# A change to a kernel

A Trainium2 kernel in Tile. Each change is traced through the code before it is run; then its result is given, and at the end why.

## The inputs

The reference program's inputs, by name, type and shape:

~~~text
L0_attn_hidden_states: float32 [4, 1024, 256]
L0_attn_queries: float32 [4, 64, 256]
L0_attn_combiners: float32 [4, 256, 64]
L0_ffn_W1: float32 [8, 256, 1024]
L0_ffn_b1: float32 [8, 1024]
L0_ffn_W2: float32 [8, 1024, 256]
L0_ffn_b2: float32 [8, 256]
L0_ffn_Wr: float32 [256, 8]
L0_ffn_br: float32 [8]
L0_c: float32 [4, 256]
L0_wmod: float32 [256, 1536]
L1_attn_w0: float32 [256, 1024]
L1_attn_w1: float32 [1024, 256]
L1_attn_w2: float32 [256, 1024]
L1_ffn_router_w: float32 [8, 256]
L1_ffn_expert_weights: float32 [8, 256, 256]
L1_c: float32 [4, 256]
L1_wmod: float32 [256, 1536]
~~~

## The kernel

This version passes the check below. Parts that the changes do not touch are left out, as marked.

~~~python
from contextlib import ExitStack
import concourse.bass as bass
import concourse.tile as tile
from concourse import mybir
from concourse.masks import make_identity
from concourse._compat import with_exitstack
F32 = mybir.dt.float32
F16 = mybir.dt.float16
I32 = mybir.dt.int32
AF = mybir.ActivationFunctionType
ALU = mybir.AluOpType
AX = mybir.AxisListType
EngineType = mybir.EngineType
ORDERED = {EngineType.PE, EngineType.Activation, EngineType.DVE, EngineType.Pool}
PSUM = bass.MemoryType.PSUM
DRAM = bass.MemoryType.DRAM
P = 128
B, S, D = 4, 1024, 256
NC = S // P
KD = D // P
E = 8
H = 1024
# ... lines 23 to 25 left out
NEVER = float(1 << 20)
LATE = 11
SPARE = 3
# ... lines 29 to 34 stand in the diff
    LATENCY, PATIENCE, GRACE = 0.12, 0.4, 0.3
    def __init__(self, rings=(), **room):
        self.room, self.rings, self.pieces = room, rings, []
    def slot(self, kind):
        return [kind, 0, False]
    def __call__(self, engine, us, do, after=(), holds=(), rank=0.0, at=0.0, lag=0.0):
        for slot in holds:
# ... lines 42 to 44 left out
    def run(self):
        room = dict(self.room)
        ring = {kind: [] for kind in self.rings}
        begun, ended, free, held = {}, {}, {}, []
        left = sorted(range(len(self.pieces)), key=lambda i: (self.pieces[i][5], i))
        t = 0.0
        while left:
            for entry in sorted(held):
                if entry[0] <= t:
# ... lines 54 to 56 left out
                    if not slot[1] and slot[0] in ring:
                        slots = ring[slot[0]]
# ... lines 59 to 98 left out
            if left:
# ... lines 100 to 108 left out
                assert later, "pieces wait for each other"
# ... lines 110 to 136 left out
):
    nc = tc.nc
    const = ctx.enter_context(tc.tile_pool(name="const", bufs=1))
    small = ctx.enter_context(tc.tile_pool(name="small", bufs=2))
    dram = ctx.enter_context(tc.tile_pool(name="dram", bufs=1, space=DRAM))
    poolW = tc.tile_pool(name="poolW", bufs=1, side="right")
    pw = poolW.__enter__()
    ps_1 = ctx.enter_context(tc.tile_pool(name="ps_1", bufs=3, space=PSUM))
    ps_2 = ctx.enter_context(tc.tile_pool(name="ps_2", bufs=2, space=PSUM))
    ps_m = ctx.enter_context(tc.tile_pool(name="ps_m", bufs=3, space=PSUM))
    def psum(pool, shape, name):
        tag = {id(ps_1): "p1", id(ps_2): "p2", id(ps_m): "pm"}[id(pool)]
        t = pool.tile([P, 512], F32, tag=tag, name=name)
        n = 1
        for s in shape[1:]:
            n *= s
        v = t[: shape[0], :n]
        if len(shape) == 3:
            v = v.rearrange("p (a b) -> p a b", b=shape[2])
        return v
# ... lines 157 to 186 left out
    for b in range(B):
# ... lines 188 to 193 left out
        if b == 1:
# ... lines 195 to 199 left out
                (rw_sb[:, :, :E], rwT),
            ):
# ... lines 202 to 208 stand in the diff
    nc.gpsimd.memset(ones, 1.0)
    rank = const.tile([P, E], F32, name="rank")
    for e in range(E):
        nc.gpsimd.memset(rank[:, e : e + 1], float(E - e))
    ones16 = const.tile([P, P], F16, name="ones16")
    nc.gpsimd.memset(ones16, 1.0)
    upto16 = const.tile([P, P], F16, name="upto16")
    past16 = const.tile([P, P], F16, name="past16")
    for dst, sign, op in ((upto16, 1, ALU.is_ge), (past16, -1, ALU.is_gt)):
        nc.gpsimd.affine_select(
# ... lines 219 to 222 left out
            base=0,
# ... lines 224 to 226 left out
    def iota(name, pattern, shape, base=0, mult=0, mask=None, pool=const):
        i = pa.tile(shape, I32, name=f"{name}_i", bufs=1)
        nc.gpsimd.iota(i, pattern=pattern, base=base, channel_multiplier=mult)
        if mask is not None:
            nc.vector.tensor_scalar(i, i, mask, None, ALU.bitwise_and)
        f = pool.tile(shape, F32, name=name, bufs=1)
# ... lines 233 to 238 stand in the diff
    expert_p = iota("expert_p", [[0, 1]], [P, 1], mult=1, mask=E - 1)
    same = iota("same", [[1, P]], [P, P], base=P, mult=-1, mask=E - 1, pool=pa)
    same16 = const.tile([P, P], F16, name="same16")
    nc.vector.tensor_scalar(same16, same, 0.0, None, ALU.is_equal)
    below16 = const.tile([P, P], F16, name="below16")
    nc.gpsimd.affine_select(
# ... lines 245 to 248 left out
        base=0,
# ... lines 250 to 257 left out
    def mod_rows(sT, w, at, n):
        pr = psum(ps_2, [B, n], "pm_mod")
# ... lines 260 to 269 left out
        shape = [src.shape[0], src.shape[1]]
# ... lines 271 to 283 left out
    def gather(dst, table, index, bound=None):
        return nc.gpsimd.indirect_dma_start(
            out=dst,
            out_offset=None,
            in_=table,
            in_offset=bass.IndirectOffsetOnAxis(ap=index, axis=0),
            bounds_check=bound,
            oob_is_err=False,
        )
    def plain(i):
        return getattr(i, "ins", i)
    class Pairs:
        def __init__(self, pool, scratch, name, n):
            def t(shape, dt, what, of=pool):
                return of.tile(shape, dt, name=f"{name}_{what}", bufs=1)
            self.n, self.J, self.name = n, blocks_of(n), name
            self.part = min(n, P // E)
            self.halves = n // self.part
            self.K = self.part * E
# ... lines 303 to 310 stand in the diff
            self.more = t([P, self.halves, P + 1], F16, "more")
            nc.vector.memset(self.more[:, :, P : P + 1], 1.0)
            self.limit = t([P, self.halves, self.J], F32, "limit")
            self.nth = t([P, self.J], F32, "nth")
            self.both = t([P, n + 1, E], F16, "both")
# ... lines 316 to 318 left out
        def route(self, scratch, logits, bias, at, k, step=1):
            cut = slice(at, at + (k - 1) * step + 1, step)
            one = self.one[:, :, cut, :]
            shape = [P, k, E]
            def t(tag):
                return scratch.tile(shape, F32, tag=f"r{k}_{tag}", name=f"r_{tag}", bufs=2)
# ... lines 325 to 330 left out
            for i in range(2):
                m = self.best[:, i, cut]
                nc.vector.tensor_reduce(m, left, AX.X, ALU.max)
                hit = t("hit")
                nc.vector.tensor_tensor(
                    hit, left, m.unsqueeze(2).to_broadcast(shape), ALU.is_equal
                )
# ... lines 338 to 344 stand in the diff
                )
                if i == 0:
                    rest = t("rest")
                    nc.vector.scalar_tensor_tensor(
                        rest, one[:, 0, :, :], -1e30, left, ALU.mult, ALU.add
                    )
                    left = rest
            both = self.both[:, at + 1 : at + (k - 1) * step + 2 : step, :]
            nc.vector.tensor_tensor(both, one[:, 0, :, :], one[:, 1, :, :], ALU.add)
        def turn(self, pool, h):
            at = h * self.part
            mine = self.both[:, at + 1 : at + self.part + 1, :]
# ... lines 357 to 370 left out
        def bases(self, pool):
            K = self.K
            pt = psum(pool, [K, self.halves], "pm_bases")
            for h in range(self.halves):
                for q in range(h + 1):
                    nc.tensor.matmul(
                        pt[:, h : h + 1],
                        lhsT=(below16 if q == h else same16)[:K, :K],
                        rhs=self.pairs[:K, q, :1],
                        start=(q == 0),
                        stop=(q == h),
                    )
# ... lines 383 to 417 stand in the diff
                nc.tensor.matmul(
                    self.pt,
                    lhsT=self.pairs[: self.K, h, :],
                    rhs=same16[: self.K, :E],
# ... lines 422 to 424 left out
        def staged(self, pool, scratch):
            def t(shape, what):
                return pool.tile(shape, F32, name=f"{self.name}_{what}", bufs=1)
# ... lines 428 to 432 left out
            R = 2 * E
# ... lines 434 to 439 left out
            self.which = scratch.tile([P, R], F32, name="g_which", bufs=1)
# ... lines 441 to 462 left out
            def t(shape, what, dt=F32):
                return scratch.tile(shape, dt, tag=f"g_{what}", name=f"g_{what}", bufs=1)
# ... lines 465 to 520 left out
            def t(shape, what, dt=F32):
                return scratch.tile(shape, dt, tag=f"g_{what}", name=f"g_{what}", bufs=1)
# ... lines 523 to 551 left out
            def t(what):
                return scratch.tile([P, J], F32, tag=f"g_{what}", name=f"g_{what}", bufs=1)
# ... lines 554 to 570 left out
        def list_weights(self, scratch):
            J, pb = self.J, self.pb
            def t(shape, what, dt=F32):
                return scratch.tile(shape, dt, tag=f"g_{what}", name=f"g_{what}", bufs=1)
# ... lines 575 to 578 left out
            nc.vector.tensor_scalar(
                wrow, expert[:, 2:], float(P), lane, ALU.mult, ALU.add
            )
            same = t([P, J], "same")
            nc.vector.tensor_tensor(same, expert[:, 2:], expert[:, :J], ALU.is_equal)
# ... lines 584 to 592 stand in the diff
                [P, self.halves, P], F16, tag="g_reached", name="g_reached", bufs=3
            )
            for h in range(self.halves):
                nc.vector.tensor_scalar(
                    reached[: self.K, h, :],
# ... lines 598 to 614 left out
        def find(self, scratch, pc, j):
# ... lines 616 to 626 left out
            nc.vector.scalar_tensor_tensor(
                self.row[:, j : j + 1], pc[:, P : P + 1], float(P), hits, ALU.mult, ALU.add
# ... lines 629 to 636 stand in the diff
            nc.vector.tensor_tensor(d, self.best[:, 0, :], self.best[:, 1, :], ALU.subtract)
# ... lines 638 to 693 stand in the diff
    gds, mds = [
# ... lines 695 to 697 left out
    for t in (*gds, *mds):
# ... lines 699 to 707 stand in the diff
    plan = Plan(p1=3, p2=2, pm=3, xn1=5, h1T=2, xn2=6, h2T=2, t1=1)
    PE, ACT, DVE, POOL = "PE", "ACT", "DVE", "POOL"
    tiles = {}
    def busy(us, cols=4 * P):
        pb = psum(ps_1, [P, 4 * P], "pm_busy")
# ... lines 713 to 716 left out
    def kept_busy(us, after, rank, at=0.0):
        ps = plan.slot("p1")
        return plan(PE, us, lambda: busy(us), after=after, holds=[ps], rank=rank, at=at)
    def mods_by_feature(which, column, at):
        ps = plan.slot("p1")
# ... lines 722 to 745 left out
        ps = plan.slot("p2")
        def mm():
            tiles["gate", i] = mod_rows(sT0, wm0, column * D, D)
# ... lines 749 to 752 left out
            lambda: gate_of(gate_rows[:, i, :], tiles["gate", i], pa),
# ... lines 754 to 757 left out
    def normalised(b, cs, key, slot, after, rank, at=0.0):
# ... lines 759 to 840 left out
                pb = tiles["pb", key, i] = psum(ps_m, [P, 2, D], "pm_b")
# ... lines 842 to 858 left out
    FIRSTS, SECONDS, SPLIT = [0.0, 1.27, 2.12, 2.24], [1.14, 3.78, 2.27, 3.07], 3
    def first_half(b, arrival):
        rank = FIRSTS[b]
        held = plan.slot("h1T")
        hT = buffer(("h1T", b), "h1T", [P, KD, NC, P])
        whole, slots = [], []
# ... lines 865 to 884 left out
        ps, gd, md = plan.slot("p1"), gds[b % 2], mds[b % 2]
# ... lines 886 to 913 left out
        before = [of_batch[b - 2]["t1"]] if b >= 2 else []
        d = plan(DVE, 0.6, diagonal, after=[*m, *before], holds=[ps], rank=rank - 0.3)
        ps, t1s = plan.slot("p1"), plan.slot("t1")
# ... lines 917 to 931 left out
        ps = plan.slot("p1")
# ... lines 933 to 951 left out
        before = of_batch[b - 2]["out"] if b >= 2 else []
# ... lines 953 to 961 left out
    def second_half(b):
        rank = SECONDS[b]
        hT, held, md = of_batch[b]["hT"], of_batch[b]["h1T"], mds[b % 2]
        outs, sums = [], {}
# ... lines 966 to 988 left out
        routed = [range(2)] if b != SPLIT else [range(1), range(1, 2)]
# ... lines 990 to 1019 left out
        for gs in routed:
# ... lines 1021 to 1024 left out
            d = plan(
                DVE,
                0.24 * 14 + 0.16 * 4 if k == NC else 0.22 * 14,
                route,
                after=[ready[g][0] for g in gs],
                holds=[ready[gs[-1]][1]],
                rank=rank - 0.2,
# ... lines 1032 to 1043 stand in the diff
                    )
                plan("SP", 4.0, store, after=back, holds=[slot], rank=rank)
    ps = plan.slot("p1")
    plan(PE, 6.5, lambda: busy(5.0), holds=[ps], at=0.5, rank=-5.0)
# ... lines 1048 to 1066 left out
        ps = plan.slot("p1")
# ... lines 1068 to 1081 left out
        ps = plan.slot("p2")
# ... lines 1083 to 1097 left out
        plan(ACT, 0.8, out_, after=[m], holds=[ps], rank=20.0)
    ps = plan.slot("p1")
# ... lines 1100 to 1110 left out
        after=[m2],
        holds=[ps2],
        rank=-0.9,
    )
    ps = plan.slot("p1")
# ... lines 1116 to 1119 left out
    for j in range(AHEAD):
        ps = plan.slot("p1")
# ... lines 1122 to 1127 left out
        first = -1.0 + 0.1 * j
        r = plan(DVE, 0.5, reach, after=[d], rank=first)
        m = plan(PE, 0.25, look, after=[r], holds=[ps], rank=first)
        plan(DVE, 0.6, find, after=[m], holds=[ps], rank=first)
# ... lines 1132 to 1135 left out
    l1 = ctx.enter_context(tc.tile_pool(name="l1", bufs=1))
# ... lines 1137 to 1140 left out
    SHA, SCA, GA, SHB, SCB, GB = range(6)
    mods1 = [l1.tile([P, B, D], F32, name=f"mod{i}") for i in range(6)]
    groups = [Pairs(l1, l1, "ga", 4 * B), Pairs(l1, l1, "gb", 3 * B)]
    mod_rows1 = dram.tile([B, 6, D], F32, name="mod_rows1")
# ... lines 1145 to 1154 stand in the diff
        pm=3,
        yg1=3,
# ... lines 1157 to 1161 left out
        hf=10,
        xg=4,
# ... lines 1164 to 1169 stand in the diff
        rx=2,
        hid=2,
    )
    RINGS = tuple(room1)
    SP = "SP"
    made = {}
    home = {"yg1": early, "h1": early, "hT1": early, "tiny": early}
    def buf(kind, shape):
        return (home[kind] if kind in home else late).tile(
            shape, F32, tag=kind, name=kind, bufs=room1[kind]
# ... lines 1180 to 1201 stand in the diff
                    nc.scalar.mul(t, t, g.w[:, 0, s : s + 1])
                else:
                    nc.scalar.activation(
                        t, t, AF.Identity, bias=bias[:, s : s + 1], scale=g.w[:, 0, s : s + 1]
                    )
            def second(b=b, s=s):
                t = made[key, c, b]
                nc.vector.scalar_tensor_tensor(
                    t[:, 0, :], t[:, 1, :], g.w[:, 1, s : s + 1], t[:, 0, :], ALU.mult, ALU.add
                )
# ... lines 1212 to 1220 stand in the diff
        slot, slotT = plan.slot(f"h{kind}"), plan.slot(f"hT{kind}")
        sh, sc = mods
        lns = {part[0]: plan.slot("ln") for part in parts}
        last, hs = [], []
        for part in parts:
# ... lines 1226 to 1302 left out
        ts = []
# ... lines 1304 to 1347 left out
    def rectified(j, hid, p1, m4):
        for i in range(4):
            m = 4 * m4 + i
            nc.scalar.activation(
# ... lines 1352 to 1354 left out
                bias=w1buf[j % 2][:, KD * H + m : KD * H + m + 1],
            )
    def values(j, hid):
        w2 = w2buf[j % 2]
        p2 = psum(ps_2, [P, D], "p2_y")
        for m in range(KH):
            nc.tensor.matmul(
                p2,
                lhsT=hid[:, m, :],
                rhs=w2[:, m * D : (m + 1) * D],
                start=(m == 0),
                stop=(m == KH - 1),
            )
        return p2
    def biased(j, p2):
# ... lines 1370 to 1377 stand in the diff
    for k in range(KD):
        loads += [(a[:, k, :], w[k * P : (k + 1) * P, :]) for a, w in ((a0, fw0), (a2, fw2))]
    for k in range(2):
        cut = slice(4 * k, 4 * k + 4)
        loads.append((a1[:, cut, :], fw1.rearrange("(k p) d -> p k d", p=P)[:, cut, :]))
    loads += [(mods1[i], mod_rows1[:, i, :].partition_broadcast(P)) for i in range(6)]
    loads += [
        (
            ew[:, e : e + 2, :, :].rearrange("p e k o -> p e (k o)"),
            ew_in[e * P : (e + 2) * P, :].rearrange("(e p) f -> p e f", p=P),
        )
# ... lines 1389 to 1412 stand in the diff
            reached = g0.reach(work, j + AHEAD)
            new = new_hidden()
# ... lines 1415 to 1423 stand in the diff
    of_block = {}
    def late_block(j):
        key = ("b", j)
        last, two = of_block.get(j - 1, {}), of_block.get(j - 2, {})
        at = float(j - turning)
        if j > turning:
            w1 = [
                plan(
# ... lines 1432 to 1436 left out
                    lag=4.5,
# ... lines 1438 to 1441 left out
        w2 = plan(
# ... lines 1443 to 1447 left out
            lag=4.5 if j < passed - 2 else 0.0,
# ... lines 1449 to 1468 left out
        rows = []
        if j + 2 < passed:
            rows = [
                plan(
# ... lines 1473 to 1477 left out
                    lag=1.5,
                )
            ]
            of_block["rows", j + 2] = rows
        ps, xTs, hids = plan.slot("pm"), plan.slot("xT"), plan.slot("hid")
        def turn():
# ... lines 1484 to 1492 stand in the diff
        hs, rs = [d, *w1], []
# ... lines 1494 to 1503 left out
        of_block[j] = {"t": [t], "hids": hids, "rs": [*rs, w2]}
    def late_values(j, hids, after):
        key = ("b", j)
        at = float(j - turning)
        p2, ys = plan.slot("p2"), plan.slot("y")
# ... lines 1509 to 1524 stand in the diff
        tc.mark_branch_hint_location("late", "LikelyTaken", [EngineType.PE])
        tc.add_manual_dep(
            nc.cur_bb.bb.instructions[-1],
            before.name,
            mybir.DependencyInfo(mybir.DependencyClass.NoSync, mybir.DependencyReason.DATA),
# ... lines 1530 to 1542 left out
    o = of_block[passed - 1]
    late_values(passed - 1, o["hids"], o["rs"])
    firsts = {}
    for c in range(FIRST // B):
        sums = combine(
# ... lines 1548 to 1560 stand in the diff
        )
    with ExitStack() as ordered:
        ordered.enter_context(tc.manual_schedule(engines=ORDERED | {EngineType.SP}))
        filled = nc.values_load(g0.filled[:1, :1], min_val=0, max_val=g0.J)
        plan.run()
    with tc.If(filled > passed, preferred_fallthrough_block=True, label="late"):
        for j in range(passed, g0.J):
            g0.find(work, g0.look(ps_m, g0.reach(work, j)), j)
            g0.fetch(xgbuf[j % 4], h_rows, j)
        for j in range(passed, g0.J):
            weights_in(j)
            weights_out(j)
            xT = rows_turned(turn_rows(j))
# ... lines 1574 to 1580 stand in the diff
    plan = Plan(rings=RINGS, **room1)
    home["tiny"] = late
    decays = {0: ones[:, :1]}
    ew_flat = ew.rearrange("p e k o -> p (e k o)")
    def fast(c, slot, slotT, ts, before):
        key = ("f", c)
        hids = []
        for m in range(KH):
# ... lines 1589 to 1628 left out
            hids.append((d, hf))
# ... lines 1630 to 1636 stand in the diff
                    if half == 0:
                        made[key, "p2", b] = psum(ps_2, [P, D], "p2_f")
                    for m in range(4 * half, 4 * half + 4):
                        nc.tensor.matmul(
                            made[key, "p2", b],
# ... lines 1642 to 1694 left out
        ps = plan.slot("pm")
# ... lines 1696 to 1709 left out
    def routed(g, c, at, slotT, ts, rank):
        key = ("m", c)
        ps = plan.slot("pm")
        last = []
        for half in range(2):
            def mm(half=half):
                if half == 0:
                    made[key, "pl"] = psum(ps_m, [P, B, ROUTER], "pm_l")
                for b in (2 * half, 2 * half + 1):
                    for k in range(KD):
                        nc.tensor.matmul(
                            made[key, "pl"][:, b, :],
                            lhsT=made["n2", c, "hT"][:, k, b, :],
                            rhs=rw_sb[:, k, :],
                            start=(k == 0),
                            stop=(k == KD - 1),
                        )
            last = [
                plan(PE, 0.95, mm, after=[*ts, *last], holds=[ps, slotT], rank=rank)
            ]
        def route():
            g.route(late, made[key, "pl"][:, :, :E], None, at, B)
        def exponents():
            x = made[key, "x"] = tiny([P, B, E + 1], "rx")
            best = g.best[:, :, at : at + B]
            nc.vector.tensor_tensor(
                x[:, :, :E],
                made[key, "pl"][:, :, :E],
                best[:, 0, :].unsqueeze(2).to_broadcast([P, B, E]),
                ALU.subtract,
            )
            nc.vector.tensor_tensor(
                x[:, :, E : E + 1],
                best[:, 1, :].unsqueeze(2),
                best[:, 0, :].unsqueeze(2),
                ALU.subtract,
            )
        def tanh():
            nc.scalar.activation(made[key, "x"], made[key, "x"], AF.Tanh, scale=0.5)
        rx = plan.slot("rx")
        d = plan(DVE, 2.9, route, after=last, holds=[ps], rank=rank - 0.1)
        x = plan(DVE, 0.4, exponents, after=[d], holds=[ps, rx], rank=rank - 0.05)
        x = plan(ACT, 0.3, tanh, after=[x], holds=[rx], rank=rank)
        return d, (x, rx)
    def shares(g, c, at, vb, x, rank):
        key = ("m", c)
# ... lines 1756 to 1778 left out
        return plan(DVE, 2.2, do, after=[x[0]], holds=[x[1]], rank=rank)
    def moved(us, after, rank, holds=(), lag=1.2):
        return plan("DMA", us, lambda: None, after=after, holds=holds, rank=rank, lag=lag)
    def closed(g, after, rank):
        key = g.name
        ps = plan.slot("pm")
        def turn():
# ... lines 1786 to 1793 stand in the diff
        )
        ps = plan.slot("pm")
        m = plan(PE, 0.15, lambda: g.total(ps_m), after=[t], holds=[ps], rank=rank)
        d = plan(DVE, 2.3, lambda: g.close(late), after=[m], holds=[ps], rank=rank)
        ps = plan.slot("pm")
        m = plan(PE, 0.15, bases, after=[t], holds=[ps], rank=rank)
        b = plan(
            ACT, 0.2, lambda: g.based(made[key, "bases"]), after=[m], holds=[ps], rank=rank
        )
        ps = plan.slot("pm")
# ... lines 1804 to 1822 stand in the diff
            made[key, "reached"] = g.reach(late, j)
        def count_():
            made[key, "counts"] = g.look(ps_m, made[key, "reached"])
# ... lines 1826 to 1828 left out
        f = plan(
            DVE,
            0.6,
            lambda: g.find(late, made[key, "counts"], j),
            after=[m],
            holds=[look],
            rank=rank - 0.4,
# ... lines 1836 to 1842 stand in the diff
                g.wrow[:1, j : j + 1], min_val=0, max_val=(E - 1) * KD * D
            )
            pt = made[key, "pt"] = psum(ps_m, [P, KD, P], "pm_x")
            for k in range(KD):
                nc.tensor.transpose(
                    pt[:, k, :], made[key, "xg"][:, k * P : (k + 1) * P], ident
                )
        def turned_():
            made[key, "xT"] = buf("xT", [P, KD, P])
# ... lines 1852 to 1857 stand in the diff
        def mm():
            made[key, "p2"] = psum(ps_2, [P, D], "p2_e")
# ... lines 1860 to 1867 left out
        def out_():
# ... lines 1869 to 1878 stand in the diff
        g = last_pairs
# ... lines 1880 to 1893 left out
        for b in range(B):
            last, st = [], plan.slot("step")
            for j in range(E // 2):
# ... lines 1897 to 1930 left out
                last = [
                    plan(
                        DVE,
                        0.95,
# ... lines 1935 to 1941 stand in the diff
                sum_, xs = made[key, "sum", b], x_sb[:, c, b, :]
                nc.vector.tensor_tensor(sum_, sum_, mods1[GB][:, b, :], ALU.mult)
                nc.vector.tensor_tensor(xs, xs, sum_, ALU.add)
            def store(b=b):
                nc.sync.dma_start(out[b, c * P : (c + 1) * P, :], x_sb[:, c, b, :])
            f = plan(DVE, 0.9, done, after=last, holds=[st], rank=rank + 0.1 * b)
# ... lines 1948 to 1960 stand in the diff
            plan("BEFORE", 0.0, lambda: None, holds=[slot, slotT], rank=-9.0)
        else:
            sums = combine(
# ... lines 1964 to 1970 stand in the diff
                gb0,
# ... lines 1972 to 1975 left out
            slot, slotT, hs, ts = normal(
                ("n1", c), c, "1", [[d] for d in sums], (SHA, SCA), c - 1.2, [range(B)]
            )
# ... lines 1979 to 2013 stand in the diff
                    base + span * j / g.J,
                )
                for j in range(g.J)
            ]
            for q in range(first, c + 1):
                done = combine(
# ... lines 2020 to 2032 stand in the diff
                        out[:, q * P : (q + 1) * P, :].rearrange("b p d -> p b d"),
                        x_sb[:, q, :, :],
                    )
                plan(SP, 0.1, store, after=done, rank=(6.4, 8.2)[which] + 0.2 * (q - first))
    with tc.manual_schedule(engines=ORDERED | {EngineType.SP}):
        plan.run()
def kernel(**inputs):
# ... lines 2040 to 2045 left out
    def rows(a):
# ... lines 2047 to 2076 left out
    given, args = {}, []
# ... lines 2078 to 2087 left out
~~~

## The check

Each version is built for the chip and then run in the instruction-level simulator with its race detector on. The run must end, and the outputs must be finite and agree with the reference within bounds. A version can fail by a data race, a semaphore race, a deadlock, NaN or inf, wrong values, a read of memory that it has not written, or a refusal by the build. The simulator fills memory that was never written with NaN and refuses most reads of bytes that still belong to an earlier tile. Tile gives a tile its slot at its first write; tiles of one tag take their slots in the order in which the code first writes them, while other ready work may be reordered; a deadlock over slots is found when the kernel is built. The race detector takes semaphore waits and drains, with what follows from them, as order. Queue order serves between TensorE's matmuls and transposes, except in the row-tile case below; on another engine it does not order a compute instruction's write after an earlier compute instruction's read, whatever the distance. It also counts as data races, when nothing orders them, two engines on one PSUM bank and 32-partition quadrant, reads included; two matmuls from different row tiles of one tiling mode into one bank and quadrant; and two Pool instructions in which different Q7 cores both read or both write the same 16 partitions, the cores being counted from each operand's start partition. A wait on an engine's compute instruction covers its earlier compute instructions. Most reads of SBUF or PSUM bytes last written under another tensor's name are refused, padding included.

## Change 1, to the kernel above

~~~diff
--- before.py
+++ after.py
@@ -29,6 +29,7 @@
 FIRST = 8
 ROUTER = 64
 AHEAD = 3
+DX = D + 2
 W1ROW = KD * H + KH
 W2ROW = KH * D + D
 class Plan:
@@ -202,7 +203,7 @@
                 nc.sync.dma_start(dst, src)
     w1buf = [pw.tile([P, W1ROW], F32, name=f"w1_{i}") for i in range(2)]
     w2buf = [pw.tile([P, W2ROW], F32, name=f"w2_{i}") for i in range(2)]
-    xgbuf = [pw.tile([P, D], F32, name=f"xg_{i}") for i in range(4)]
+    xgbuf = [pw.tile([P, DX], F32, name=f"xg_{i}") for i in range(4)]
     ident = const.tile([P, P], F32, name="ident")
     make_identity(nc, ident)
     ones = const.tile([P, P], F32, name="ones")
@@ -233,6 +234,7 @@
         nc.gpsimd.tensor_copy(f, i)
         return f
     lane = iota("lane", [[0, 1]], [P, 1], mult=1)
+    twice = iota("twice", [[2 * P, NC * B]], [P, NC * B], mult=2)
     count = iota("count", [[1, P]], [P, P])
     count16 = const.tile([P, P], F16, name="count16")
     nc.gpsimd.tensor_copy(count16, count)
@@ -303,8 +305,11 @@
             self.one = t([P, 2, n, E], F16, "one")
             self.best = t([P, 2, n], F32, "best")
             self.w = t([P, 2, n], F32, "w")
-            self.pos = t([P, 2, n], F32, "pos")
-            self.slot = t([P, 2, n], I32, "slot")
+            self.meta = t([P, n, 2], F32, "meta")
+            nc.vector.tensor_copy(self.meta[:, :, 1], twice[:, :n])
+            self.beyond = t([P, 2], F32, "beyond")
+            nc.vector.memset(self.beyond, float(2 * n * P))
+            self.code = t([P, self.J], F32, "code")
             self.row = t([P, self.J], I32, "row")
             self.wrow = t([P, self.J], I32, "wrow")
             self.start = t([P, E], F32, "start")
@@ -338,7 +343,12 @@
                 nc.vector.tensor_tensor(
                     hit, hit, rank.unsqueeze(1).to_broadcast(shape), ALU.mult
                 )
-                first = scratch.tile([P, k], F32, tag=f"r{k}_first", name="r_first", bufs=2)
+                if i == 0:
+                    first = self.meta[:, cut, 0]
+                else:
+                    first = scratch.tile(
+                        [P, k], F32, tag=f"r{k}_first", name="r_first", bufs=2
+                    )
                 nc.vector.tensor_reduce(first, hit, AX.X, ALU.max)
                 nc.vector.tensor_tensor(
                     one[:, i, :, :], hit, first.unsqueeze(2).to_broadcast(shape), ALU.is_equal
@@ -383,35 +393,6 @@
             return pt
         def based(self, pt):
             nc.scalar.copy(self.base[: self.K], pt)
-        def ranks(self, pool):
-            K, part = self.K, self.part
-            pr = psum(pool, [P, self.n, E], "pm_rank")
-            for h in range(self.halves):
-                cut = slice(h * part, (h + 1) * part)
-                nc.tensor.matmul(
-                    pr[:, cut, :],
-                    lhsT=upto16,
-                    rhs=self.both[:, h * part + 1 : (h + 1) * part + 1, :],
-                    start=True,
-                    stop=False,
-                )
-                for q in range(h + 1):
-                    nc.tensor.matmul(
-                        pr[:, cut, :],
-                        lhsT=self.pairs[:K, q, :],
-                        rhs=(below16 if q == h else same16)[:K, :K],
-                        start=False,
-                        stop=(q == h),
-                    )
-            return pr
-        def places(self, scratch, pr):
-            n = self.n
-            r = scratch.tile([P, 2 * n, E], F32, tag="g_mine", name="r_r", bufs=1)
-            r = r.rearrange("p (i k) e -> p i k e", i=2)
-            nc.vector.tensor_tensor(
-                r, self.one, pr.unsqueeze(1).to_broadcast([P, 2, n, E]), ALU.mult
-            )
-            nc.vector.tensor_reduce(self.pos, r, AX.X, ALU.add)
         def total(self, pool):
             self.pt = psum(pool, [P, E], "pm_total")
             for h in range(self.halves):
@@ -584,9 +565,15 @@
             nc.vector.scalar_tensor_tensor(
                 self.wrow, same, NEVER, wrow, ALU.mult, ALU.add
             )
+            nc.vector.tensor_scalar(
+                self.code, self.pb[:, 0, :], -1.0, float(E), ALU.mult, ALU.add
+            )
         def list_experts(self):
             nc.vector.tensor_scalar(
                 self.wrow, self.pb[:, 0, :], float(KD * D), None, ALU.mult
+            )
+            nc.vector.tensor_scalar(
+                self.code, self.pb[:, 0, :], -1.0, float(E), ALU.mult, ALU.add
             )
         def reach(self, scratch, j):
             reached = scratch.tile(
@@ -629,8 +616,30 @@
             )
         def fetch(self, dst, rows, j):
             gather(dst, rows, self.row[:, j : j + 1])
+        def aim(self, scratch, xg, j):
+            dest = scratch.tile([P, 1], I32, tag="g_dest", name="g_dest", bufs=8)
+            nc.vector.scalar_tensor_tensor(
+                dest,
+                xg[:, D : D + 1],
+                self.code[:, j : j + 1],
+                xg[:, D + 1 : D + 2],
+                ALU.not_equal,
+                ALU.add,
+            )
+            return dest
+        def put(self, table, dest, y):
+            return plain(
+                nc.gpsimd.indirect_dma_start(
+                    out=table,
+                    out_offset=bass.IndirectOffsetOnAxis(ap=dest, axis=0),
+                    in_=y,
+                    in_offset=None,
+                    bounds_check=2 * self.n * P - 1,
+                    oob_is_err=False,
+                )
+            )
         def weights(self, scratch):
-            n, up1, origin = self.n, self.up1, self.origin
+            n = self.n
             def t(shape, what, dt=F32):
                 return scratch.tile(shape, dt, tag=f"g_{what}", name=f"g_{what}", bufs=1)
             d = t([P, n], "d")
@@ -638,56 +647,24 @@
             nc.scalar.activation(d, d, AF.Tanh, scale=0.5)
             for i, sign in ((0, 0.5), (1, -0.5)):
                 nc.vector.tensor_scalar(self.w[:, i, :], d, sign, 0.5, ALU.mult, ALU.add)
-            start = t([P, E], "start1")
-            nc.vector.memset(start[:, E - 1 :], 0.0)
-            nc.vector.tensor_copy(start[:, : E - 1], origin[:, 1:E])
-            own = t([P, E], "own_n")
-            nc.vector.tensor_tensor(own, up1[:, 1:], up1[:, :E], ALU.subtract)
-            jump = t([P, E], "jump")
-            nc.vector.tensor_tensor(jump, origin[:, E:], start, ALU.subtract)
-            one = self.one.rearrange("p i n e -> p (i n) e")
-            of = []
-            for what, by in (("at", start), ("own", own), ("jump", jump)):
-                yield
-                mine = t([P, 2 * n, E], "mine")
-                nc.vector.tensor_tensor(
-                    mine, one, by.unsqueeze(1).to_broadcast([P, 2 * n, E]), ALU.mult
-                )
-                yield
-                r = t([P, 2 * n], f"of_{what}")
-                nc.vector.tensor_reduce(r, mine, AX.X, ALU.add)
-                of.append(r)
-            yield
-            at, own, jump = of
-            pos = self.pos.rearrange("p i n -> p (i n)")
-            nc.vector.scalar_tensor_tensor(own, own, float(P), pos, ALU.mult, ALU.is_lt)
-            nc.vector.tensor_tensor(own, own, jump, ALU.mult)
-            nc.vector.tensor_tensor(at, at, own, ALU.add)
-            nc.vector.tensor_scalar(at, at, float(P), -1.0, ALU.mult, ALU.add)
-            nc.vector.tensor_tensor(
-                self.slot.rearrange("p i n -> p (i n)"), at, pos, ALU.add
-            )
-        def slots(self, scratch):
-            n = self.n
-            def t(shape, what, dt=F32):
-                return scratch.tile(shape, dt, tag=f"g_{what}", name=f"g_{what}", bufs=1)
-            move = t([P, E], "move")
-            nc.vector.tensor_scalar(move, self.start, float(P), -1.0, ALU.mult, ALU.add)
-            mine = t([P, 2 * n, E], "mine")
-            nc.vector.tensor_tensor(
-                mine,
-                self.one.rearrange("p i n e -> p (i n) e"),
-                move.unsqueeze(1).to_broadcast([P, 2 * n, E]),
-                ALU.mult,
-            )
-            slot = t([P, 2 * n], "slotf")
-            nc.vector.tensor_reduce(slot, mine, AX.X, ALU.add)
-            nc.vector.tensor_tensor(
-                self.slot.rearrange("p i n -> p (i n)"),
-                slot,
-                self.pos.rearrange("p i n -> p (i n)"),
-                ALU.add,
-            )
+    puts = {}
+    def put(name, *args):
+        ins = groups_of[name].put(values_of[name], *args)
+        for others in (name, f"{name} read"):
+            tc.declare_no_dep(ins, group=others, reason="other places")
+        tc.add_to_no_dep_group(name, ins)
+        puts.setdefault(name, []).append(ins)
+    def behind(ins, those):
+        for before in those:
+            tc.add_manual_dep(
+                ins,
+                before.name,
+                mybir.DependencyInfo(
+                    mybir.DependencyClass.Sync, mybir.DependencyReason.DATA
+                ),
+                reason="every pair has its values",
+            )
+    groups_of, values_of = {}, {}
     modT = const.tile([P, 4, B, KD], F32, name="modT")
     gates0 = dram.tile([B, 2, D], F32, name="gates0")
     SA, CA, SB, CB = range(4)
@@ -699,9 +676,10 @@
         nc.gpsimd.memset(t, 0.0)
     g0 = Pairs(const, pa, "g0", NC * B)
     g0.staged(const, pa)
-    h_rows = dram.tile([B * S + 1, D], F32, name="h_rows")
+    h_rows = dram.tile([B * S + 1, DX], F32, name="h_rows")
     for k in range(KD):
         nc.sync.dma_start(h_rows[B * S :, k * P : (k + 1) * P], ones[:1, :])
+    nc.sync.dma_start(h_rows[B * S :, D:], g0.beyond[:1, :])
     sT0 = silu_of(0, c0)
     sT1 = silu_of(1, c1)
     gate_rows = pa.tile([B, 2, D], F32, name="gate_rows", bufs=1)
@@ -1032,12 +1010,21 @@
             )
             for g in gs:
                 of_batch["route", b, g] = d
+            def mark(k=k, at=at):
+                first = at - at % B
+                nc.sync.dma_start(
+                    h_rows[first * P : (first + k * B) * P, D:].rearrange(
+                        "(c b p) d -> b p c d", b=B, p=P
+                    )[at % B],
+                    g0.meta[:, at : at + (k - 1) * B + 1 : B, :],
+                )
+            plan("SP", 1.0, mark, after=[d], rank=rank)
             for g in gs:
                 back, slot, key = backs[g]
                 def store(g=g, key=key):
                     at = 4 * g * B * P
                     nc.sync.dma_start(
-                        h_rows[at : at + 4 * B * P, :].rearrange(
+                        h_rows[at : at + 4 * B * P, :D].rearrange(
                             "(c b p) d -> b p c d", b=B, p=P
                         )[b],
                         tiles["xn", key],
@@ -1145,10 +1132,8 @@
     early = ctx.enter_context(tc.tile_pool(name="early", bufs=1))
     poolF = tc.tile_pool(name="poolF", bufs=2, side="right")
     work = poolF.__enter__()
-    y0 = dram.tile([g0.J * P, D], F32, name="y0")
-    for j in range(g0.J - SPARE, g0.J):
-        for k in range(KD):
-            nc.sync.dma_start(y0[j * P : (j + 1) * P, k * P : (k + 1) * P], ones)
+    y0 = dram.tile([2 * B * S, D], F32, name="y0")
+    groups_of["g0"], values_of["g0"] = g0, y0
     room1 = dict(
         p1=3,
         p2=2,
@@ -1164,6 +1149,7 @@
         xT=3,
         y=3,
         reached=3,
+        dest=8,
         diff=2,
         step=2,
         ln=3,
@@ -1180,22 +1166,24 @@
         )
     def tiny(shape, tag, n=2, dt=F32):
         return home["tiny"].tile(shape, dt, tag=tag, name=tag, bufs=n)
-    def combine(key, c, kind, y, g, tile_of, bias, gate, after, rank, at=0.0):
+    def combine(key, c, kind, g, tile_of, bias, gate, after, rank, at=0.0, stage=None):
         done = []
         for b in range(B):
             s = tile_of(b)
             slot = plan.slot(kind)
-            got = []
-            for i in range(2):
-                def fetch(b=b, s=s, i=i):
-                    if i == 0:
-                        made[key, c, b] = buf(kind, [P, 2, D])
-                    gather(made[key, c, b][:, i, :], y, g.slot[:, i, s : s + 1])
-                got.append(
-                    plan(
-                        POOL, 1.28, fetch, after=after, holds=[slot], rank=rank, at=at, lag=1.5
+            def fetch(b=b, s=s):
+                t = made[key, c, b] = buf(kind, [P, 2, D])
+                y = values_of[g.name][2 * s * P : 2 * (s + 1) * P, :]
+                ins = plain(nc.sync.dma_start(t, y.rearrange("(p i) d -> p i d", i=2)))
+                if stage is not None:
+                    tc.declare_no_dep(
+                        ins, group=g.name, keep=puts[g.name][:stage], reason="other places"
                     )
-                )
+                    tc.add_to_no_dep_group(f"{g.name} read", ins)
+                behind(ins, puts[g.name][:stage])
+            got = plan(
+                SP, 0.1, fetch, after=after, holds=[slot], rank=rank, at=at, lag=2.7
+            )
             def first(b=b, s=s):
                 t = made[key, c, b][:, 0, :]
                 if bias is None:
@@ -1212,9 +1200,9 @@
                 nc.vector.tensor_tensor(t[:, 0, :], t[:, 0, :], gate[:, b, :], ALU.mult)
                 xs = x_sb[:, c, b, :]
                 nc.vector.tensor_tensor(xs, xs, t[:, 0, :], ALU.add)
-            a = plan(ACT, 0.45, first, after=[got[0]], holds=[slot], rank=rank)
+            a = plan(ACT, 0.6, first, after=[got], holds=[slot], rank=rank)
             done.append(
-                plan(DVE, 1.35, second, after=[got[1], a], holds=[slot], rank=rank + 0.01 * b)
+                plan(DVE, 1.35, second, after=[a], holds=[slot], rank=rank + 0.01 * b)
             )
         return done
     def normal(key, c, kind, after, mods, rank, parts):
@@ -1370,8 +1358,11 @@
         y = work.tile([P, D], F32, tag="y", name="y", bufs=3)
         nc.vector.tensor_tensor(y, p2, w2buf[j % 2][:, KH * D :], ALU.add)
         return y
-    def kept(j, y):
-        return plain(nc.sync.dma_start(y0[j * P : (j + 1) * P, :], y))
+    dests, ys0 = {}, {}
+    def aimed(j):
+        dests[j] = g0.aim(work, xgbuf[j % 4], j)
+    def kept(j):
+        put("g0", dests[j], ys0[j])
     def new_hidden():
         return work.tile([P, KH, P], F32, tag="hid", name="hid")
     loads = []
@@ -1389,24 +1380,24 @@
         for e in range(0, E, 2)
     ]
     turning, passed = g0.J - LATE, g0.J - SPARE
-    steps = g0.weights(work)
     def once(j):
-        if j == 3:
-            g0.places(work, g0.ranks(ps_m))
         if j in (4, 5):
             gate_of(rows1[:, 3 * j - 10, :], rows1[:, 3 * j - 10, :], work)
         if j == 5:
             nc.sync.dma_start(mod_rows1, rows1)
-        if j >= 6:
-            next(steps, None)
+        if j == 6:
+            g0.weights(work)
         if 8 <= j < 8 + len(loads):
             nc.sync.dma_start(*loads[j - 8])
     with tc.manual_schedule(engines=ORDERED | {EngineType.SP}):
         for j in range(2):
             g0.fetch(xgbuf[j], h_rows, j)
         xT, hid = rows_turned(turn_rows(0)), None
+        aimed(0)
         for j in range(turning):
             weights_in(j + 1)
+            if j > 1:
+                kept(j - 2)
             if j:
                 weights_out(j)
             g0.fetch(xgbuf[(j + 2) % 4], h_rows, j + 2)
@@ -1415,9 +1406,10 @@
             for m4 in range(2):
                 rectified(j, new, hidden(j, xT, m4), m4)
             xT = rows_turned(turn_rows(j + 1))
+            aimed(j + 1)
             g0.find(work, g0.look(ps_m, reached), j + AHEAD)
             if j:
-                kept(j - 1, biased(j - 1, values(j - 1, hid)))
+                ys0[j - 1] = biased(j - 1, values(j - 1, hid))
             hid = new
             once(j)
     plan = Plan(rings=RINGS, **room1)
@@ -1484,9 +1476,10 @@
             made[key, "pt"] = turn_rows(j)
         def turned_():
             made[key, "xT"] = rows_turned(made[key, "pt"])
+            aimed(j)
         if j > turning:
             t = plan(PE, 0.27, turn, after=of_block.get(("rows", j), []), holds=[ps], rank=at - 0.6)
-            d = plan(DVE, 0.45, turned_, after=[t], holds=[ps, xTs], rank=at - 0.6)
+            d = plan(DVE, 0.6, turned_, after=[t], holds=[ps, xTs], rank=at - 0.6)
         else:
             made[key, "xT"] = xT
             t = d = plan("BEFORE", 0.0, lambda: None, holds=[xTs], rank=-9.0)
@@ -1509,16 +1502,19 @@
         def mm():
             made[key, "p2"] = values(j, made[key, "hid"])
         def out_():
-            made[key, "y"] = biased(j, made[key, "p2"])
+            ys0[j] = biased(j, made[key, "p2"])
         if j == passed - 1:
             plan(PE, 0.05, expected, after=after, rank=at + 1.4)
         v = plan(PE, 3.55, mm, after=after, holds=[p2, hids], rank=at + 1.5)
         d = plan(DVE, 0.45, out_, after=[v], holds=[p2, ys], rank=at)
         of_block["kept", j] = plan(
-            SP, 0.1, lambda: kept(j, made[key, "y"]), after=[d], holds=[ys], rank=at, lag=2.2
+            POOL, 1.0, lambda: kept(j), after=[d], holds=[ys], rank=at, lag=2.2
         )
         return [d]
     made[("b", turning - 1), "hid"] = hid
+    of_block["kept", turning - 2] = plan(
+        POOL, 1.0, lambda: kept(turning - 2), at=0.4, rank=-2.0, lag=2.2
+    )
     def expected():
         ordered.close()
         before = [i for i in nc.cur_bb.bb.instructions if i.engine == EngineType.PE][-1]
@@ -1548,13 +1544,13 @@
             "c1",
             c,
             "yg1",
-            y0[: turning * P, :],
             g0,
             lambda b, c=c: c * B + b,
             None,
             gb0,
-            [of_block["kept", turning - 1]],
+            [of_block["kept", turning - 2], of_block["kept", turning - 1]],
             50.0 + c,
+            stage=turning,
         )
         firsts[c] = normal(
             ("n1", c), c, "1", [[d] for d in sums], (SHA, SCA), 50.0 + c, [range(B)]
@@ -1574,7 +1570,8 @@
             hid = new_hidden()
             for m4 in range(2):
                 rectified(j, hid, hidden(j, xT, m4), m4)
-            kept(j, biased(j, values(j, hid)))
+            aimed(j)
+            g0.put(y0, dests[j], biased(j, values(j, hid)))
     poolF.__exit__(None, None, None)
     poolW.__exit__(None, None, None)
     late = ctx.enter_context(tc.tile_pool(name="late", bufs=1, side="right"))
@@ -1630,7 +1627,7 @@
         sums, squares = [], []
         for b in range(B):
             ps = plan.slot("p2")
-            rank = c + 0.37 + 0.1 * b
+            rank = c + 0.5 + 0.1 * b
             last = []
             for half in range(2):
                 def mm(b=b, half=half):
@@ -1786,8 +1783,6 @@
             made[key, "turn"] = g.turn(ps_m, 0)
         def bases():
             made[key, "bases"] = g.bases(ps_m)
-        def ranks():
-            made[key, "ranks"] = g.ranks(ps_m)
         m = plan(PE, 0.3, turn, after=after, holds=[ps], rank=rank)
         t = plan(
             ACT, 0.7, lambda: g.turned(made[key, "turn"], 0), after=[m], holds=[ps], rank=rank
@@ -1804,19 +1799,8 @@
         m = plan(PE, 0.4, lambda: g.across(ps_m), after=[d], holds=[ps], rank=rank)
         e = plan(DVE, 0.2, g.list_experts, after=[m], holds=[ps], rank=rank)
         d = plan(DVE, 1.1, lambda: g.limits(late), after=[e, b], holds=[ps], rank=rank)
-        ps = plan.slot("pm")
-        m = plan(PE, 0.3, ranks, after=[t], holds=[ps], rank=rank + 0.3)
-        s = plan(
-            DVE,
-            0.8,
-            lambda: g.places(late, made[key, "ranks"]),
-            after=[m],
-            holds=[ps],
-            rank=rank + 0.3,
-        )
-        s = plan(DVE, 0.8, lambda: g.slots(late), after=[d, s], rank=rank + 0.5)
-        return d, e, s
-    def block(g, j, rows, y, lists, experts, stored, rank):
+        return d, e
+    def block(g, j, rows, lists, experts, stored, rank):
         key = (g.name, j)
         look = plan.slot("pm")
         def reach():
@@ -1836,7 +1820,7 @@
         )
         xg, ps, xTs = plan.slot("xg"), plan.slot("pm"), plan.slot("xT")
         def fetch():
-            made[key, "xg"] = buf("xg", [P, D])
+            made[key, "xg"] = buf("xg", [P, DX])
             g.fetch(made[key, "xg"], rows, j)
         def turn():
             made[key, "at"] = nc.tensor.value_load(
@@ -1852,6 +1836,10 @@
             nc.scalar.copy(made[key, "xT"], made[key, "pt"])
         f = plan(POOL, 1.28, fetch, after=[f, *stored], holds=[xg], rank=rank - 0.3)
         f = moved(0.5, [f], rank - 0.35, [xg], 1.0)
+        def aim():
+            made[key, "dest"] = g.aim(late, made[key, "xg"], j)
+        to = plan.slot("dest")
+        aimed = plan(DVE, 0.16, aim, after=[f, experts], holds=[xg, to], rank=rank - 0.2)
         m = plan(PE, 0.28, turn, after=[f, experts], holds=[xg, ps], rank=rank - 0.2)
         a = plan(ACT, 0.45, turned_, after=[m], holds=[ps, xTs], rank=rank - 0.2)
         p2, ys = plan.slot("p2"), plan.slot("y")
@@ -1869,10 +1857,10 @@
             made[key, "y"] = buf("y", [P, D])
             nc.scalar.copy(made[key, "y"], made[key, "p2"])
         def store():
-            nc.sync.dma_start(y[j * P : (j + 1) * P, :], made[key, "y"])
+            put(g.name, made[key, "dest"], made[key, "y"])
         m = plan(PE, 0.87, mm, after=[a], holds=[xTs, p2], rank=rank)
         a = plan(ACT, 0.45, out_, after=[m], holds=[p2, ys], rank=rank - 0.2)
-        s = plan(SP, 0.35, store, after=[a], holds=[ys], rank=rank - 0.2)
+        s = plan(POOL, 1.0, store, after=[a, aimed], holds=[ys, to], rank=rank - 0.2)
         return moved(0.5, [s], rank - 0.4, [ys], 1.6)
     def dense(c, slotT, ts, d, x, rank):
         key = ("d", c)
@@ -1935,7 +1923,7 @@
                         out_,
                         after=[m, x, *last],
                         holds=[ps, st],
-                        rank=rank + 0.1 * b + 0.02 * j - 0.5,
+                        rank=rank + 0.1 * b + 0.02 * j - 0.3,
                     )
                 ]
             def done(b=b):
@@ -1948,13 +1936,16 @@
             plan(SP, 0.1, store, after=[f], rank=rank)
     last_pairs = Pairs(l1, l1, "gc", B)
     lasts = {"decay": [], 0: [], 1: []}
-    y_of = [dram.tile([g.J * P, D], F32, name=f"{g.name}_y") for g in groups]
-    rows_of = [dram.tile([g.n * P + 1, D], F32, name=f"{g.name}_rows") for g in groups]
+    for g in groups:
+        groups_of[g.name] = g
+        values_of[g.name] = dram.tile([2 * g.n * P, D], F32, name=f"{g.name}_y")
+    rows_of = [dram.tile([g.n * P + 1, DX], F32, name=f"{g.name}_rows") for g in groups]
     vbs = [l1.tile([P, g.n], F32, name=f"{g.name}_vb") for g in groups]
     stored = {0: [], 1: []}
     for g, rows in zip(groups, rows_of):
         for k in range(KD):
             nc.sync.dma_start(rows[g.n * P :, k * P : (k + 1) * P], ones[:1, :])
+        nc.sync.dma_start(rows[g.n * P :, D:], g.beyond[:1, :])
     for c in range(NC):
         if c in firsts:
             slot, slotT, ts = plan.slot("h1"), plan.slot("hT1"), []
@@ -1964,7 +1955,6 @@
                 "c1",
                 c,
                 "yg1",
-                y0,
                 g0,
                 lambda b, c=c: c * B + b,
                 None,
@@ -1979,35 +1969,40 @@
         sums, decay = fast(c, slot, slotT, ts, lasts["decay"])
         lasts["decay"] = decay
         slot, slotT, hs, ts = normal(
-            ("n2", c), c, "2", [[d] for d in sums], (SHB, SCB), 7.65 if c == NC - 1 else c + 0.92, [range(B)]
+            ("n2", c), c, "2", [[d] for d in sums], (SHB, SCB), c + 1.1, [range(B)]
         )
         which = 0 if c < 4 else 1
         if c == NC - 1:
-            d, x = routed(last_pairs, c, 0, slotT, ts, 7.46)
-            dense(c, slotT, ts, d, x, 8.23)
+            d, x = routed(last_pairs, c, 0, slotT, ts, c + 1.1)
+            dense(c, slotT, ts, d, x, c + 1.2)
             continue
         g, first = groups[which], 4 * which
         at = (c - first) * B
-        d, x = routed(g, c, at, slotT, ts, c + 1.05)
+        d, x = routed(g, c, at, slotT, ts, c + 1.1)
         shares(g, c, at, vbs[which], x, c + 1.5)
         lasts[which].append(d)
         def store(c=c, at=at, which=which):
             nc.sync.dma_start(
-                rows_of[which][at * P : (at + B) * P, :].rearrange("(b p) d -> p b d", p=P),
+                rows_of[which][at * P : (at + B) * P, :D].rearrange("(b p) d -> p b d", p=P),
                 made["n2", c, "h"],
+            )
+        def mark(at=at, which=which, g=g):
+            nc.sync.dma_start(
+                rows_of[which][at * P : (at + B) * P, D:].rearrange("(b p) d -> p b d", p=P),
+                g.meta[:, at : at + B, :],
             )
         stored[which].append(
             plan(SP, 0.1, store, after=hs, holds=[slot], rank=c + 1.1, lag=3.5)
         )
+        stored[which].append(plan(SP, 0.1, mark, after=[d], rank=c + 1.1, lag=2.5))
         if c in (3, 6):
-            lists, experts, slots = closed(g, lasts[which], c + 0.97)
-            base, span = ([4.57, 1.5], [7.35, 0.66])[which]
+            lists, experts = closed(g, lasts[which], c + 0.9)
+            base, span = ((4.0, 2.2), (7.0, 0.9))[which]
             ys = [
                 block(
                     g,
                     j,
                     rows_of[which],
-                    y_of[which],
                     lists,
                     experts,
                     stored[which],
@@ -2020,13 +2015,12 @@
                     "c2",
                     q,
                     "yg2",
-                    y_of[which],
                     g,
                     lambda b, q=q, first=first: (q - first) * B + b,
                     vbs[which],
                     mods1[GB],
-                    [*ys, slots],
-                    (6.49, 7.89)[which] + 0.2 * (q - first),
+                    ys,
+                    (6.3, 8.2)[which] + 0.2 * (q - first),
                 )
                 def store(q=q):
                     nc.sync.dma_start(
~~~

### Trace

1. Hunks in order.
- `DX = D + 2` = 258; `xgbuf` widens to [P, 258].
- `twice` is a new iota [P, 32] in `const`.
- `Pairs` loses `pos` and `slot`, and gains `meta` [P, n, 2], `beyond` [P, 2] and `code` [P, J].
- `route` puts the first choice's `first` into `meta[:, cut, 0]`.
- `ranks`, `places`, `slots` and the tail of `weights` go. `code` is written in `list_weights` and `list_experts`.
- `aim` and `put` are new, with helpers `put` and `behind`.
- `h_rows` widens; `mark` stores `meta`; `store` is cut to `:D`.
- `y0` becomes [8192, 256], indexed by pair.
- `combine` uses one SP load for two Pool gathers.
- The main loop, late blocks, If body and group blocks scatter instead of storing.
- Ranks and durations shift; `dest=8` joins the rooms.

2. `twice`: pattern `[[2 * P, NC * B]]`, `mult=2` gives 256·s + 2·p. Slot 0, lane 0 gives 0; slot 1, lane 3 gives 262; slot 31, lane 127 gives 7936 + 254 = 8190. All are exact in fp32. The Pool engine writes it and `nc.vector.tensor_copy(self.meta[:, :, 1], twice[:, :n])` reads it; n is 32, 16, 12 or 4, within 32 columns. Closed.

3. Does `meta[:, :, 0]` hold the first expert's code? `hit` is equality times `rank`, with column e holding E − e, so the maximum is E − e for the lowest tied e. The following `is_equal` on that same `first` marks the same expert in `one[:, 0]`. For i = 1 a scratch tile is used, so the first choice is not overwritten. The view [P, k] takes `unsqueeze(2)` as `self.best[:, i, cut]` already does. Closed.

4. The arithmetic of `aim`: (xg[D] not_equal code) + xg[D+1], with `code` = 8 − expert. If the block's expert is the token's first choice the destination is 2·token, else 2·token + 1. A token's two experts differ, since `rest` subtracts 1e30 at the first choice. `combine` reads rows `2 * s * P : 2 * (s + 1) * P` as `(p i) d`, so lane p gets rows 2(sP+p) and 2(sP+p)+1, and `g.w[:, 0]`, `g.w[:, 1]` follow that order. They agree.

5. Padding lanes gather row n·P. For g0 both extra columns hold 2·32·128 = 8192, so the destination is 8193 against a bound of 8191, and it is dropped by `oob_is_err=False`. For ga it is 4097 against 4095, for gb 3073 against 3071. The extra columns of that row are written by `nc.sync.dma_start(h_rows[B * S :, D:], g0.beyond[:1, :])` and the like for `rows`. No unwritten byte is gathered there.

6. Are the other extra columns written before the first gather? In the first plan `mark` follows route piece `d`. For k = 8 and at = b, `first` = 0, rows 0 to 4095, view [b] is [P, 8, 2], and the source is `meta[:, b : b+29 : 4, :]`, also 8 columns. For a half, at = 16 + b gives rows 2048 to 4095 with k = 4. The assignment of `at` itself is in left-out lines. The gathers read the whole of `h_rows`, so Tile sees every store. For the groups, `stored[which]` includes the mark, placed after `d`. Closed on the printed lines.

7. Operand legality. `aim` is a VectorE operation with two SBUF inputs and a pointer scalar, all starting at partition 0, which avoids the quadrant hang the Trainium skill describes for VectorE. The int32 output holds whole numbers. The scatter is issued from gpsimd, as the skill's DMA page requires for an indirect transfer. That page also demands unique destinations within one DMA: a block has one expert, and a token occurs once under an expert, so valid destinations are distinct; dropped ones write nothing. The `combine` load is plain and belongs on sync.

8. Main loop. j = 0: no put; j = 1: `ys0[0]` is set; j = 2: `kept(0)`, and so on. The last trip, j = turning − 1, issues `kept(turning - 3)` and sets `ys0[turning - 2]`. The plan then holds `kept(turning - 2)` and `late_values(turning - 1, …)`. Each block is put once. `y` has 3 slots; the tile of block j+3 needs the put of block j, which is issued on Pool long before. `dest` has 8 slots and lives about three blocks. No cycle over slots is visible.

9. Ordering of puts and reads of `y0`. Puts are excused from each other and from `"g0 read"`. Destinations are unique across blocks, so no two puts share bytes. The early combine keeps `puts["g0"][:turning]` and waits on each through `behind` with Sync edges; its plan piece follows `kept` for turning − 2 and turning − 1, so the list has those entries. The previous version already limited this stage's reads to `y0[: turning * P, :]`, so the pairs of c = 0 and 1 lie in those blocks, and later puts touch other rows. Late combines have no exemption and wait for all puts; the If body uses `g0.put` directly, with ordinary tracking. The semaphores come from Tile.

10. Is `xgbuf` rewritten before `aimed` reads it? In the straight loop, `aimed(j + 1)` is traced at trip j, and the buffer is refilled at trip j + 3. In `late_block` the refill `rows` for j + 2 overwrites the buffer of j − 2, now also read by `aimed(j)` inside `turned_`. The record is `"t": [t]`, the PE piece only, and the refill's `after` is left out. If it names only `t`, the traced order of the refill and the DVE piece rests on the plan's times: `turned_` has rank at − 0.6 and the longer 0.6 us, while the refill serves a block four later. If DVE were busy with a rank-50 filler at that moment, the refill could be traced first, giving wrong destinations. This stays a possible fault, not a proved one. In `block` each block fetches into an `xg` tile of its own, so this hazard does not arise there; `aimed` has `holds=[xg, to]`.

11. `weights` now has no `yield`, so `g0.weights(work)` at j = 6 runs directly, and `steps` has no printed caller. The local `aimed` in `block` shadows the helper only there. `values_of` and `groups_of` for ga and gb are filled before the chunk loop. Waits that went with `slots` are replaced by `ys`; `closed` returns two values and is unpacked into two.

12. `code` in `list_weights` reads `self.pb[:, 0, :]`, the field `list_experts` uses as the expert number. For the staged g0 its content comes from unseen lines, though `limits` is scheduled on the same held PSUM slot for the groups. Growth of SBUF is tens of bytes per tile, so no sum is needed.

13. Weighing. The index algebra, padding, uniqueness and waits agree. The riskiest new access is the early `y0` load beside later puts, closed by `behind(ins, puts[g.name][:stage])` with distinct rows. The remaining doubt is step 10. The forecast is a pass, with moderate confidence.

Verdict before the run: it passes the check (chance of passing: 62 in 100).

### Result

The version passed the check.

## Why change 1 passed

A near version deadlocked:

~~~text
DeadlockException: Deadlock detected!
Tile g_dest_9665 (needed by I-9666, InstTensorScalarPtr from kernel.py::621) is waiting for a slot of tag 'g_dest' (without tag= or offset=, a tile's tag is its name) of pool 'late' (bufs=6); all of that tag's slots are held by g_dest_9447, g_dest_9455, g_dest_9470, g_dest_9489, g_dest_9598, g_dest_9661.
If the tiles on a line above must be live at the same time, raise bufs= for their tag or give some of them another tag.
  line 2074, in kernel: with tile.TileContext(nc) as tc:
~~~

From that version to this one (the hunks that bear on the fault; 2 others are left out):

~~~diff
--- before.py
+++ after.py
@@ -618,5 +618,5 @@
             gather(dst, rows, self.row[:, j : j + 1])
         def aim(self, scratch, xg, j):
-            dest = scratch.tile([P, 1], I32, tag="g_dest", name="g_dest", bufs=6)
+            dest = scratch.tile([P, 1], I32, tag="g_dest", name="g_dest", bufs=8)
             nc.vector.scalar_tensor_tensor(
                 dest,
@@ -1150,4 +1150,5 @@
         y=3,
         reached=3,
+        dest=8,
         diff=2,
         step=2,
@@ -1836,5 +1839,6 @@
         def aim():
             made[key, "dest"] = g.aim(late, made[key, "xg"], j)
-        aimed = plan(DVE, 0.16, aim, after=[f, experts], holds=[xg], rank=rank - 0.2)
+        to = plan.slot("dest")
+        aimed = plan(DVE, 0.16, aim, after=[f, experts], holds=[xg, to], rank=rank - 0.2)
         m = plan(PE, 0.28, turn, after=[f, experts], holds=[xg, ps], rank=rank - 0.2)
         a = plan(ACT, 0.45, turned_, after=[m], holds=[ps, xTs], rank=rank - 0.2)
@@ -1857,5 +1861,5 @@
         m = plan(PE, 0.87, mm, after=[a], holds=[xTs, p2], rank=rank)
         a = plan(ACT, 0.45, out_, after=[m], holds=[p2, ys], rank=rank - 0.2)
-        s = plan(POOL, 1.0, store, after=[a, aimed], holds=[ys], rank=rank - 0.2)
+        s = plan(POOL, 1.0, store, after=[a, aimed], holds=[ys, to], rank=rank - 0.2)
         return moved(0.5, [s], rank - 0.4, [ys], 1.6)
     def dense(c, slotT, ts, d, x, rank):
~~~

The change gives each group block a `g_dest` tile that lives from `aim` on DVE to the scatter on Pool, past the transpose, matmuls and ACT copy. `with tc.manual_schedule` fixes the engine order from the plan, so a plan with more blocks between aim and store than there are tiles can deadlock: a put that would free a tile may stand behind work ordered after the waiting aim.

`to = plan.slot("dest")`, held by `aimed` and by the store (`holds=[ys, to]`), with `dest=8` in `room1` and `bufs=8` in `aim`, keeps that count. The plan and the pool then agree on eight.

The near version had `bufs=6`, no `dest` room and no `to`. From aim to store its printed pieces held only `xg`, `xT`, `y` and the PSUM slots. With 4 + 3 + 3 of the first three, more than six blocks could be between aim and store. Its message names `g_dest_9665`, needed by I-9666 and waiting in pool `late`, with all six slots held. Likely a put that would free one stood behind work ordered after that DVE instruction; the message does not print that chain.

The deciding rule, from the message and the check, is that a tile needs a free slot of its tag at its first write. No run of bufs of 8 without the hold, or of the hold with six, is shown.

On a chip. No chip run of this version is shown, and a pass in the simulator leaves that open.

The trace in hindsight. The forecast was right. Steps 4, 5 and 9 carried it: destinations, dropped padding, and the early load behind its puts.

Step 12 is false in "Growth of SBUF is tens of bytes per tile": `twice` alone adds 32 × 4 = 128 bytes per partition.

Step 8 closes slots only for the `work` loop ("No cycle over slots is visible"). Step 10 quotes `holds=[xg, to]` beside the `xg` tile but never counts `dest` from aim to store in pool `late`, where the near version stuck. In step 10 the reader of the buffer of j − 2 is block j − 2's own call, `aimed(j - 2)`; `aimed(j)` reads `xgbuf[j % 4]`, which the refill for j + 2 does not touch.

Steps 6, 10 and 12 rested in part on left-out lines; the pass settles step 10's doubt about the refill for this schedule.

To carry over. When a change to a hand-planned schedule adds a tile written on one engine and freed several stages later on another, check that the plan holds a slot for it from first write to last read, and that its room equals the tag's `bufs`.
